# A change to a kernel

A Trainium2 kernel in Tile for eight cores. Each change is traced through the code before it is run; then its result is given, and at the end why.

## The inputs

From the reference program:

~~~python
kernel_name = 'mk_prb_d1_jaxref_r8_14e9fd'
_drawn_inputs = setup_float32
def setup_float32(seed: int=0):
    np.random.seed(seed)
    _w = jnp.asarray
    def _L0_attn_setup():
        import jax, jax.numpy as jnp
        import numpy as np
        B, T = (4, 256)
        D_MODEL = 128
        N_HEADS = 8
        HEAD_DIM = 32
        KV_LRANK = 64
        def _orthogonalize_per_head(w):
            chunks = w.reshape(N_HEADS, HEAD_DIM, D_MODEL)
            def ns(m):
                A = m @ m.T
                Bm = 1.5 * jnp.eye(HEAD_DIM, dtype=m.dtype) - 0.5 * A
                return Bm @ m
            return jax.vmap(ns)(chunks).reshape(w.shape)
        key = jax.random.key(0)
        ks = jax.random.split(key, 6)
        def lin(k, out_dim, in_dim):
            bound = 1.0 / np.sqrt(in_dim)
            return jax.random.uniform(k, (out_dim, in_dim), jnp.float32, -bound, bound)
        Wq = _orthogonalize_per_head(lin(ks[0], N_HEADS * HEAD_DIM, D_MODEL))
        return {'x': jax.random.normal(ks[1], (B, T, D_MODEL), jnp.float32), 'Wq': Wq, 'Wkv_down': lin(ks[2], KV_LRANK, D_MODEL), 'Wk_up': lin(ks[3], N_HEADS * HEAD_DIM, KV_LRANK), 'Wv_up': lin(ks[4], N_HEADS * HEAD_DIM, KV_LRANK), 'Wo': lin(ks[5], D_MODEL, N_HEADS * HEAD_DIM)}
    _L0_attn_in = _L0_attn_setup()
    def _L0_ffn_setup():
        import jax, jax.numpy as jnp
        import numpy as np
        TOP_K = 2
        key = jax.random.key(0)
        ks = jax.random.split(key, 5)
        B, T, D, F, E = (2, 256, 128, 512, 8)
        x = jax.random.normal(ks[0], (B, T, D), dtype=jnp.float32)
        router_w = jax.random.normal(ks[1], (D, E + 1), dtype=jnp.float32) * 0.02
        router_b = jax.random.normal(ks[2], (E + 1,), dtype=jnp.float32) * 0.02
        w1 = jax.random.normal(ks[3], (E, D, F), dtype=jnp.float32) * 0.02
        w2 = jax.random.normal(ks[4], (E, F, D), dtype=jnp.float32) * 0.02
        return {'x': x, 'router_w': router_w, 'router_b': router_b, 'w1': w1, 'w2': w2}
    _L0_ffn_in = _L0_ffn_setup()
    _d = {'L0_attn_x': _L0_attn_in['x'], 'L0_attn_Wq': _L0_attn_in['Wq'], 'L0_attn_Wkv_down': _L0_attn_in['Wkv_down'], 'L0_attn_Wk_up': _L0_attn_in['Wk_up'], 'L0_attn_Wv_up': _L0_attn_in['Wv_up'], 'L0_attn_Wo': _L0_attn_in['Wo'], 'L0_ffn_router_w': _L0_ffn_in['router_w'], 'L0_ffn_router_b': _L0_ffn_in['router_b'], 'L0_ffn_w1': _L0_ffn_in['w1'], 'L0_ffn_w2': _L0_ffn_in['w2']}
    _x0 = _d['L0_attn_x']
    _d['L0_attn_x'] = jax.random.normal(jax.random.fold_in(jax.random.key(0), 1), (4, 1024, 128), dtype=_x0.dtype)
    del _x0
    return _d
def setup_float32(seed=0):
    import zlib
    import numpy as np
    out = dict(_drawn_inputs(seed))
    spreads = {}
    factors = {'L0_attn_Wq': 7.567,
     'L0_attn_Wkv_down': 7.632,
     'L0_attn_Wk_up': 7.562,
     'L0_attn_Wv_up': 6.046,
     'L0_attn_Wo': 6.062,
     'L0_ffn_router_b': 36.296,
     'L0_ffn_w1': 45.68,
     'L0_ffn_w2': 41.517,
     'L0_ffn_router_w': 8.0}
    for name, (base, spread) in spreads.items():
        noise = np.random.default_rng([zlib.crc32(name.encode()), seed]).standard_normal(out[name].shape)
        drawn = base * np.exp(spread * noise) if base else spread * noise
        out[name] = jnp.asarray(drawn.astype(out[name].dtype))
    for name, factor in factors.items():
        out[name] = (out[name] * factor).astype(out[name].dtype)
    return out
def setup_inputs():
    return {k: jnp.asarray(v).astype(jnp.bfloat16) for k, v in setup_float32(0).items()}
~~~

## The kernel

This version passes the check below. Lines that stand in the diff are not repeated here, as marked.

~~~python
from concourse import mybir
import concourse.bass as bass
from concourse.masks import make_identity
dt = mybir.dt
AF = mybir.ActivationFunctionType
ALU = mybir.AluOpType
AX = mybir.AxisListType
F32, BF, FH = dt.float32, dt.bfloat16, dt.float16
SCALE = 32 ** -0.5
EULER = 2.718281828459045
def input_shard_spec():
    return {"L0_attn_x": (("core_a", "core_b"), None, None)}
def kernel(tc, ins, outs):
    nc = tc.nc
    out = outs[0]
    x = ins["L0_attn_x"]
    PE, ACT, DVE, POOL, SP = nc.tensor, nc.scalar, nc.vector, nc.gpsimd, nc.sync
# ... lines 18 to 297 stand in the diff
            cc.remote_dma_broadcast_einops(every[:], res[:].rearrange("p n d -> p (n d)"), remote_sem=recv, repeat="R p f -> S p R f")
            cc.wait_inc(recv, 16, acquire=[every[:]])
        SP.dma_start(out=out.rearrange("b (h p n) d -> p (b h) (n d)", h=2, p=128, n=4), in_=every[:])
~~~

## The check

Each version is built for the chip and then run in the instruction-level simulator with its race detector on. The run must end, and the outputs must be finite and agree with the reference within bounds. A version can fail by a data race, a semaphore race, a deadlock, NaN or inf, wrong values, a read of memory that it has not written, or a refusal by the build. The simulator fills memory that was never written with NaN and refuses most reads of bytes that still belong to an earlier tile. Tile gives a tile its slot at its first write; tiles of one tag take their slots in the order in which the code first writes them, while other ready work may be reordered; a deadlock over slots is found when the kernel is built. The race detector takes semaphore waits and drains, with what follows from them, as order. Queue order serves between TensorE's matmuls and transposes, except in the row-tile case below; on another engine it does not order a compute instruction's write after an earlier compute instruction's read, whatever the distance. It also counts as data races, when nothing orders them, two engines on one PSUM bank and 32-partition quadrant, reads included; two matmuls from different row tiles of one tiling mode into one bank and quadrant; and two Pool instructions in which different Q7 cores both read or both write the same 16 partitions, the cores being counted from each operand's start partition. A wait on an engine's compute instruction covers its earlier compute instructions. Most reads of SBUF or PSUM bytes last written under another tensor's name are refused, padding included.

## Change 1, to the kernel above

~~~diff
--- before.py
+++ after.py
@@ -18,280 +18,384 @@
     pid = nc.partition_id()
     half = pid % 2
     with tc.tile_pool(name="sb", bufs=1) as sb, \
-         tc.tile_pool(name="pp", bufs=6) as pp, \
-         tc.tile_pool(name="big", bufs=3, space=bass.MemoryType.PSUM) as big, \
+         tc.tile_pool(name="pp", bufs=16) as pp, \
+         tc.tile_pool(name="psE", bufs=2, space=bass.MemoryType.PSUM) as psE, \
+         tc.tile_pool(name="psS", bufs=3, space=bass.MemoryType.PSUM) as psS, \
          tc.tile_pool(name="one", bufs=1, space=bass.MemoryType.PSUM) as one:
-        def ps(shape, dtype, name):
-            return big.tile(shape, dtype, name=name, tag="big")
+        def pE(shape, dtype, name):
+            return psE.tile(shape, dtype, name=name, tag="E")
+        def pS(shape, dtype, name):
+            return psS.tile(shape, dtype, name=name, tag="S")
+        xv = x[0].rearrange("(h p n) d -> h p n d", h=2, p=128, n=4)
         x_all = sb.tile([128, 8, 128], BF, name="x_all")
-        xv = x[0].rearrange("(h p n) d -> p h n d", h=2, p=128, n=4)
-        SP.dma_start(out=x_all[:, 0:4, :], in_=xv[:, 0])
-        SP.dma_start(out=x_all[:, 4:8, :], in_=xv[:, 1])
-        wq_r = sb.tile([128, 2, 128], BF, name="wq_r")
-        ACT.dma_start(out=wq_r[:], in_=ins["L0_attn_Wq"].rearrange("(j p) d -> p j d", p=128))
-        wkd = sb.tile([64, 128], BF, name="wkd")
-        ACT.dma_start(out=wkd[:], in_=ins["L0_attn_Wkv_down"][:, :])
+        SP.dma_start(out=x_all[:, 0:4, :], in_=xv[bass.ds(half, 1)].rearrange("h p n d -> p (h n) d"))
         wku_r = sb.tile([128, 2, 64], BF, name="wku_r")
         ACT.dma_start(out=wku_r[:], in_=ins["L0_attn_Wk_up"].rearrange("(j p) d -> p j d", p=128))
         wvu_r = sb.tile([128, 2, 64], BF, name="wvu_r")
         ACT.dma_start(out=wvu_r[:], in_=ins["L0_attn_Wv_up"].rearrange("(j p) d -> p j d", p=128))
-        w1 = sb.tile([128, 8, 512], BF, name="w1")
-        w1v = ins["L0_ffn_w1"].rearrange("e d f -> d e f")
-        SP.dma_start(out=w1[:, 0:2, :], in_=w1v[:, 0:2])
+        SP.dma_start(out=x_all[:, 4:8, :], in_=xv[bass.ds(1 - half, 1)].rearrange("h p n d -> p (h n) d"))
+        wkd = sb.tile([64, 128], BF, name="wkd")
+        SP.dma_start(out=wkd[:], in_=ins["L0_attn_Wkv_down"][:, :])
+        wq_r = sb.tile([128, 2, 128], BF, name="wq_r")
+        SP.dma_start(out=wq_r[:], in_=ins["L0_attn_Wq"].rearrange("(j p) d -> p j d", p=128))
         rw = sb.tile([128, 9], BF, name="rw")
         SP.dma_start(out=rw[:], in_=ins["L0_ffn_router_w"][:, :])
         rb = sb.tile([1, 9], BF, name="rb")
         SP.dma_start(out=rb[:], in_=ins["L0_ffn_router_b"].rearrange("(a e) -> a e", a=1))
-        SP.dma_start(out=w1[:, 2:5, :], in_=w1v[:, 2:5])
-        SP.dma_start(out=w1[:, 5:8, :], in_=w1v[:, 5:8])
+        w1 = sb.tile([128, 8, 512], BF, name="w1")
+        w1v = ins["L0_ffn_w1"].rearrange("e d f -> d e f")
+        for e in range(0, 8, 2):
+            SP.dma_start(out=w1[:, e:e + 2, :], in_=w1v[:, e:e + 2])
+        wo_r = sb.tile([128, 256], BF, name="wo_r")
+        SP.dma_start(out=wo_r[:], in_=ins["L0_attn_Wo"][:, :])
         w2 = sb.tile([128, 8, 4, 128], BF, name="w2")
         w2v = ins["L0_ffn_w2"].rearrange("e (p c) d -> p e c d", c=4)
         SP.dma_start(out=w2[:, 0:4], in_=w2v[:, 0:4])
         SP.dma_start(out=w2[:, 4:8], in_=w2v[:, 4:8])
-        wo_r = sb.tile([128, 256], BF, name="wo_r")
-        SP.dma_start(out=wo_r[:], in_=ins["L0_attn_Wo"][:, :])
-        idb = sb.tile([128, 128], BF, name="idb")
-        make_identity(nc, idb[:])
-        idh = sb.tile([128, 128], FH, name="idh")
-        DVE.tensor_copy(idh[:], idb[:])
-        ones = sb.tile([128, 128], BF, name="ones")
-        POOL.memset(ones[:], 1.0)
-        wqT = sb.tile([128, 4, 128], FH, name="wqT")
-        POOL.memset(wqT[:], 0.0)
-        wkT = sb.tile([128, 4, 128], FH, name="wkT")
-        POOL.memset(wkT[:], 0.0)
-        kb = sb.tile([128, 1], F32, name="kb")
-        POOL.memset(kb[:], 0.0)
-        POOL.memset(kb[32:33, :], 1.0)
-        POOL.memset(kb[96:97, :], 1.0)
-        nm = sb.tile([128, 4, 4, 128], FH, name="nm")
-        POOL.memset(nm[:], 0.0)
-        ebase = sb.tile([128, 4, 9], F32, name="ebase")
-        POOL.memset(ebase[:], EULER)
-        mhalf = sb.tile([128, 8], F32, name="mhalf")
-        POOL.memset(mhalf[:], -0.5)
-        iot = sb.tile([128, 9], F32, name="iot")
-        POOL.iota(iot[:], [[1, 9]], base=0, channel_multiplier=0, allow_small_or_imprecise_dtypes=True)
-        ACT.preload_act_table(AF.Gelu)
-        t0 = ps([128, 256], BF, "t0")
-        for j in range(2):
-            PE.transpose(t0[:, j * 128:(j + 1) * 128], wq_r[:, j, :], idb[:])
-        ACT.activation(wqT[:].rearrange("d p (h w) -> d p h w", h=2)[:, :, :, 0:32],
-                       t0[:].rearrange("d (p h w) -> d p h w", p=4, h=2), AF.Copy, scale=SCALE)
-        t1 = ps([64, 512], BF, "t1")
-        for j in range(2):
-            PE.transpose(t1[:, j * 128:(j + 1) * 128], wku_r[:, j, :], idb[:])
-            PE.transpose(t1[:, 256 + j * 128:256 + (j + 1) * 128], wvu_r[:, j, :], idb[:])
-        wkvT = sb.tile([64, 512], BF, name="wkvT")
-        ACT.copy(wkvT[:], t1[:])
-        t2 = ps([128, 512], F32, "t2")
-        PE.matmul(t2[:], wkd[:], wkvT[:], start=True, stop=True)
-        ACT.copy(wkT[:].rearrange("d p (h w) -> d p h w", h=2)[:, :, :, 0:32],
-                 t2[:, 0:256].rearrange("d (p h w) -> d p h w", p=4, h=2))
-        wvT = sb.tile([128, 256], FH, name="wvT")
-        ACT.copy(wvT[:], t2[:, 256:512])
-        st = sb.tile([128, 8, 6], F32, name="st")
-        mv = sb.tile([128, 8, 2], F32, name="mv")
-        for n in range(8):
-            DVE.bn_stats(st[:, n, :], x_all[:, n, :])
-        for n in range(8):
-            DVE.bn_aggr(mv[:, n, :], st[:, n, :])
-        ve = sb.tile([128, 8], F32, name="ve")
-        DVE.tensor_scalar(ve[:], mv[:, :, 1], 1e-5, None, ALU.add)
-        rstd = sb.tile([128, 8], F32, name="rstd")
-        POOL.tensor_tensor(rstd[:], ve[:], mhalf[:], ALU.pow)
-        xn = sb.tile([128, 8, 128], FH, name="xn")
-        for n in range(8):
-            DVE.tensor_scalar(xn[:, n, :], x_all[:, n, :], mv[:, n, 0:1], rstd[:, n:n + 1], ALU.subtract, ALU.mult)
-        xnT = sb.tile([128, 1024], FH, name="xnT")
-        for g in range(2):
-            t3 = ps([128, 512], FH, "t3")
+        with tc.manual_schedule(engines={mybir.EngineType.PE, mybir.EngineType.Activation, mybir.EngineType.DVE, mybir.EngineType.Pool}):
+            wz = sb.tile([128, 512], BF, name="wz")
+            DVE.memset(wz[:], 0.0)
+            idb = sb.tile([128, 128], BF, name="idb")
+            make_identity(nc, idb[:])
+            ACT.preload_act_table_set("natural_log_exp_and_others")
+            epsb = sb.tile([128, 1], F32, name="epsb")
+            DVE.memset(epsb[:], 1e-5)
+            ones = sb.tile([128, 128], BF, name="ones")
+            POOL.memset(ones[:], 1.0)
+            wqT = sb.tile([128, 4, 128], FH, name="wqT")
+            DVE.memset(wqT[:], 0.0)
+            wkT = sb.tile([128, 4, 128], FH, name="wkT")
+            DVE.memset(wkT[:], 0.0)
+            idh = sb.tile([128, 128], FH, name="idh")
+            POOL.tensor_copy(idh[:], idb[:])
+            kb = sb.tile([128, 1], F32, name="kb")
+            POOL.memset(kb[:], 0.0)
+            POOL.memset(kb[32:33, :], 1.0)
+            POOL.memset(kb[96:97, :], 1.0)
+            iot = sb.tile([128, 9], F32, name="iot")
+            POOL.iota(iot[:], [[1, 9]], base=0, channel_multiplier=0, allow_small_or_imprecise_dtypes=True)
+            v = sb.tile([128, 8, 8, 33], FH, name="v")
+            POOL.memset(v[:, :, :, 32:33], 1.0)
+            nm = sb.tile([128, 4, 4, 128], FH, name="nm")
+            tw = pE([128, 1024], F32, "tw")
+            for i in range(9):
+                PE.matmul(tw[:, 0:512], wz[:, 0:128], wz[:], start=True, stop=True)
+            t1 = pS([64, 512], BF, "t1")
+            for j in range(2):
+                PE.transpose(t1[:, j * 128:(j + 1) * 128], wku_r[:, j, :], idb[:])
+                PE.transpose(t1[:, 256 + j * 128:256 + (j + 1) * 128], wvu_r[:, j, :], idb[:])
+            wkvT = sb.tile([64, 512], BF, name="wkvT")
+            ACT.copy(wkvT[:], t1[:])
+            st = sb.tile([128, 8, 6], F32, name="st")
+            mv = sb.tile([128, 8, 2], F32, name="mv")
+            rstd = sb.tile([128, 8], F32, name="rstd")
+            lv = sb.tile([128, 8], F32, name="lv")
+            nmr = sb.tile([128, 8], F32, name="nmr")
+            xn = sb.tile([128, 8, 128], FH, name="xn")
+            xnT = sb.tile([128, 1024], FH, name="xnT")
+            xq = xnT[:, 0:512]
+            def stats(g):
+                for n in range(4 * g, 4 * g + 4):
+                    DVE.bn_stats(st[:, n, :], x_all[:, n, :])
+            def aggr(g):
+                for n in range(4 * g, 4 * g + 4):
+                    DVE.bn_aggr(mv[:, n, :], st[:, n, :])
+            def root(g):
+                s_ = slice(4 * g, 4 * g + 4)
+                ACT.activation(lv[:, s_], mv[:, s_, 1], AF.Ln, bias=epsb[:])
+                ACT.activation(rstd[:, s_], lv[:, s_], AF.Exp, scale=-0.5)
+            def xn_dve(n):
+                DVE.tensor_scalar(xn[:, n, :], x_all[:, n, :], mv[:, n, 0:1], rstd[:, n:n + 1], ALU.subtract, ALU.mult)
+            def xn_act(n):
+                ACT.activation(xn[:, n, :], x_all[:, n, :], AF.Identity, bias=nmr[:, n:n + 1], scale=rstd[:, n:n + 1])
+            def mknmr(g):
+                s_ = slice(4 * g, 4 * g + 4)
+                DVE.scalar_tensor_tensor(nmr[:, s_], mv[:, s_, 0], -1.0, rstd[:, s_], ALU.mult, ALU.mult)
+            def xpose(g):
+                t3 = pS([128, 512], FH, "t3")
+                for n in range(4):
+                    PE.transpose(t3[:, n * 128:(n + 1) * 128], xn[:, g * 4 + n, :], idh[:])
+                DVE.tensor_copy(xnT[:, g * 512:(g + 1) * 512], t3[:])
+            stats(0)
+            aggr(0)
+            root(0)
+            t4 = pS([128, 512], BF, "t4")
             for n in range(4):
-                PE.transpose(t3[:, n * 128:(n + 1) * 128], xn[:, g * 4 + n, :], idh[:])
-            (DVE.tensor_copy if g == 0 else ACT.copy)(xnT[:, g * 512:(g + 1) * 512], t3[:])
-        xq = sb.tile([128, 512], FH, name="xq")
-        DVE.tensor_copy(xq[:], xnT[:, bass.ds(half * 512, 512)])
-        qT, kT = [], []
-        v = sb.tile([128, 8, 256], FH, name="v")
-        def proj_qk(p):
-            tq = ps([128, 512], F32, "tq")
-            PE.matmul(tq[:], wqT[:, p, :], xq[:], start=True, stop=True)
-            q = sb.tile([128, 512], FH, name=f"qT{p}")
-            DVE.tensor_copy(q[:], tq[:])
-            qT.append(q)
-            tk = ps([128, 1024], F32, "tk")
-            for c in range(2):
-                PE.matmul(tk[:, c * 512:(c + 1) * 512], wkT[:, p, :], xnT[:, c * 512:(c + 1) * 512], start=True, stop=True)
-            k = sb.tile([128, 1024], FH, name=f"kT{p}")
-            if p == 0:
-                ACT.activation(k[:], tk[:], AF.Identity, bias=kb[:])
-            else:
-                DVE.tensor_scalar(k[:], tk[:], kb[:], None, ALU.add)
-            kT.append(k)
-        def proj_v(g):
-            tv = ps([128, 4, 256], F32, "tv")
+                PE.transpose(t4[:, n * 128:(n + 1) * 128], x_all[:, n, :], idb[:])
+            xrT = sb.tile([128, 512], BF, name="xrT")
+            DVE.tensor_copy(xrT[:], t4[:])
+            stats(1)
+            t0 = pE([128, 256], BF, "t0")
+            for j in range(2):
+                PE.transpose(t0[:, j * 128:(j + 1) * 128], wq_r[:, j, :], idb[:])
+            t2 = pS([128, 512], F32, "t2")
+            PE.matmul(t2[:], wkd[:], wkvT[:], start=True, stop=True)
+            t5 = pS([128, 6, 16], F32, "t5")
             for n in range(4):
-                PE.matmul(tv[:, n, :], xnT[:, (4 * g + n) * 128:(4 * g + n + 1) * 128], wvT[:], start=True, stop=True)
-            DVE.tensor_copy(v[:, 4 * g:4 * g + 4, :], tv[:])
-        hT = sb.tile([128, 8, 4, 512], BF, name="hT")
-        def ffn1(e, c2):
-            th = ps([128, 2, 512], F32, "th")
-            for i in range(2):
-                c = c2 * 2 + i
-                PE.matmul(th[:, i, :], w1[:, e, :].rearrange("d (p c) -> d c p", c=4)[:, c, :], xq[:], start=True, stop=True)
-            ACT.activation(hT[:, e, 2 * c2:2 * c2 + 2, :], th[:], AF.Gelu)
-        mx = sb.tile([128, 4, 2, 4, 2], F32, name="mx")
-        qA = {}
-        def smax(p, n, c):
-            tS = ps([128, 2, 512], F32, "tS")
-            for h in range(2):
-                PE.matmul(tS[:, h, :], qT[p][64 * h:64 * h + 64, n * 128:(n + 1) * 128],
-                          kT[p][64 * h:64 * h + 64, c * 512:(c + 1) * 512], start=True, stop=True)
-            DVE.tensor_reduce(mx[:, p, c, n, :], tS[:], AX.X, ALU.max, negate=True)
-        def fin_max(p):
-            DVE.tensor_tensor(nm[:, p].rearrange("q n (a b) -> q n a b", a=2)[:, :, :, 32], mx[:, p, 0], mx[:, p, 1], ALU.min)
-            tm = ps([128, 512], FH, "tm")
+                PE.matmul(t5[:, n, 0:9], xrT[:, n * 128:(n + 1) * 128], rw[:], start=True, stop=True)
+            PE.matmul(t5[:, 4, 0:9], ones[:], rw[:], start=True, stop=True)
+            PE.matmul(t5[:, 5, 0:9], ones[0:1, :], rb[:], start=True, stop=True)
+            mknmr(0)
+            xn_act(1)
+            xn_dve(0)
+            xn_dve(2)
+            xn_dve(3)
+            ACT.activation(wqT[:].rearrange("d p (h w) -> d p h w", h=2)[:, :, :, 0:32],
+                           t0[:].rearrange("d (p h w) -> d p h w", p=4, h=2), AF.Copy, scale=SCALE)
+            ACT.copy(wkT[:].rearrange("d p (h w) -> d p h w", h=2)[:, :, :, 0:32],
+                     t2[:, 0:256].rearrange("d (p h w) -> d p h w", p=4, h=2))
+            wvT = sb.tile([128, 256], FH, name="wvT")
+            aggr(1)
+            root(1)
+            lg = sb.tile([128, 6, 9], F32, name="lg")
+            DVE.tensor_copy(lg[:], t5[:, :, 0:9])
+            xpose(0)
+            qT, kT, qA, Pt, avt = {}, {}, {}, {}, {}
+            hT = sb.tile([128, 8, 4, 512], BF, name="hT")
+            mx = sb.tile([128, 4, 2, 4, 2], F32, name="mx")
+            woT = sb.tile([64, 4, 128], FH, name="woT")
+            G = sb.tile([128, 8, 512], BF, name="G")
+            def proj_q(p):
+                tq = pS([128, 512], F32, "tq")
+                PE.matmul(tq[:], wqT[:, p, :], xq, start=True, stop=True)
+                qT[p] = sb.tile([128, 512], FH, name=f"qT{p}")
+                DVE.tensor_copy(qT[p][:], tq[:])
+            def proj_k(p, c):
+                if c == 0:
+                    kT[p] = sb.tile([128, 1024], FH, name=f"kT{p}")
+                tk = pS([128, 512], F32, "tk")
+                PE.matmul(tk[:], wkT[:, p, :], xnT[:, c * 512:(c + 1) * 512], start=True, stop=True)
+                ACT.activation(kT[p][:, c * 512:(c + 1) * 512], tk[:], AF.Identity, bias=kb[:])
+            def proj_kk(p):
+                kT[p] = sb.tile([128, 1024], FH, name=f"kT{p}")
+                tk = pE([128, 1024], F32, "tk")
+                for c in range(2):
+                    PE.matmul(tk[:, c * 512:(c + 1) * 512], wkT[:, p, :], xnT[:, c * 512:(c + 1) * 512], start=True, stop=True)
+                ACT.activation(kT[p][:], tk[:], AF.Identity, bias=kb[:])
+            def proj_v(g):
+                tv = pE([128, 4, 256], F32, "tv")
+                for n in range(4):
+                    PE.matmul(tv[:, n, :], xnT[:, (4 * g + n) * 128:(4 * g + n + 1) * 128], wvT[:], start=True, stop=True)
+                ACT.copy(v[:, 4 * g:4 * g + 4, :, 0:32], tv[:].rearrange("k n (h w) -> k n h w", w=32))
+            def ffn1(e, c2):
+                th = pE([128, 2, 512], F32, "th")
+                for i in range(2):
+                    c = c2 * 2 + i
+                    PE.matmul(th[:, i, :], w1[:, e, :].rearrange("d (p c) -> d c p", c=4)[:, c, :], xq, start=True, stop=True)
+                ACT.activation(hT[:, e, 2 * c2:2 * c2 + 2, :], th[:], AF.Gelu)
+            def smax(p, n, c):
+                tS = [pS([128, 512], F32, "tS") for _ in range(2)]
+                for h in range(2):
+                    PE.matmul(tS[h][:], qT[p][64 * h:64 * h + 64, n * 128:(n + 1) * 128],
+                              kT[p][64 * h:64 * h + 64, c * 512:(c + 1) * 512], start=True, stop=True)
+                for h in range(2):
+                    DVE.tensor_reduce(mx[:, p, c, n, h:h + 1], tS[h][:], AX.X, ALU.max, negate=True)
+            def fin_max(p):
+                DVE.tensor_tensor(nm[:, p].rearrange("q n (a b) -> q n a b", a=2)[:, :, :, 32], mx[:, p, 0], mx[:, p, 1], ALU.min)
+                tm = pS([128, 512], F32, "tm")
+                PE.matmul(tm[:], wqT[:, p, :], xq, start=True, stop=False, skip_group_check=True)
+                for n in range(4):
+                    PE.matmul(tm[:, n * 128:(n + 1) * 128], nm[:, p, n, :], idh[:], start=False, stop=True, skip_group_check=True)
+                qA[p] = sb.tile([128, 512], FH, name=f"qA{p}")
+                DVE.tensor_copy(qA[p][:], tm[:])
+            acc = one.tile([128, 4, 128], F32, name="acc")
+            first = [True]
+            def acc_mm(n, lhsT, rhs, stop=False):
+                PE.matmul(acc[:, n, :], lhsT, rhs, start=first[0], stop=stop, skip_group_check=True)
+                first[0] = False
+            def expu(p, kt):
+                tE = pE([128, 2, 512], F32, "tE")
+                for h in range(2):
+                    PE.matmul(tE[:, h, :], kT[p][64 * h:64 * h + 64, kt * 128:(kt + 1) * 128],
+                              qA[p][64 * h:64 * h + 64, :], start=True, stop=True)
+                P = pp.tile([128, 2, 512], BF, name="P")
+                ACT.activation(P[:], tE[:], AF.Exp)
+                Pt[p, kt] = P
+            def avmm(p, kt):
+                if kt == 0:
+                    avt[p] = pS([128, 4, 2, 33], F32, "av")
+                P = Pt[p, kt]
+                for n in range(4):
+                    for h in range(2):
+                        PE.matmul(avt[p][:, n, h, :], P[:, h, n * 128:(n + 1) * 128], v[:, kt, 2 * p + h, :],
+                                  start=(kt == 0 and n == 0 and h == 0), stop=(kt == 7), skip_group_check=True)
+            at_ = {}
+            def norm1(p):
+                a = avt[p]
+                R = sb.tile([128, 4, 2], F32, name=f"R{p}")
+                DVE.reciprocal(R[:], a[:, :, :, 32])
+                at = sb.tile([128, 4, 2, 32], FH, name=f"at{p}")
+                DVE.tensor_tensor(at[:], a[:, :, :, 0:32], R[:].unsqueeze(3).to_broadcast([128, 4, 2, 32]), ALU.mult)
+                at_[p] = at
+            def norm2(p):
+                tt = pS([64, 512], FH, "tt")
+                for n in range(4):
+                    PE.transpose(tt[:, n * 128:(n + 1) * 128], at_[p][:, n].rearrange("q h w -> q (h w)"), idh[:])
+                aT = sb.tile([64, 512], FH, name=f"aT{p}")
+                DVE.tensor_copy(aT[:], tt[:])
+                at_[p] = aT
+            def norm3(p):
+                for n in range(4):
+                    acc_mm(n, at_[p][:, n * 128:(n + 1) * 128], woT[:, p, :], stop=(p == 3))
+            def ffn2(i):
+                e, c = divmod(i, 4)
+                for n in range(4):
+                    acc_mm(n, hT[:, e, c, n * 128:(n + 1) * 128], w2[:, e, c, :])
+            proj_k(0, 0)
+            proj_q(0)
+            b49 = [128, 4, 9]
+            T49 = lambda nm_: sb.tile(b49, F32, name=nm_)
+            lo, l1, l2, l3, u, ex, g1, g2, g = [T49(q) for q in ("lo", "l1", "l2", "l3", "u", "ex", "g1", "g2", "g")]
+            POOL.tensor_tensor(l1[:], lg[:, 4:5, :].to_broadcast(b49), mv[:, 0:4, 0:1].to_broadcast(b49), ALU.mult)
+            POOL.tensor_tensor(l2[:], lg[:, 0:4, :], l1[:], ALU.subtract)
+            POOL.tensor_tensor(l3[:], l2[:], rstd[:, 0:4].unsqueeze(2).to_broadcast(b49), ALU.mult)
+            POOL.tensor_tensor(lo[:], l3[:], lg[:, 5:6, :].to_broadcast(b49), ALU.add)
+            m8 = sb.tile([128, 4, 8], F32, name="m8")
+            i8 = sb.tile([128, 4, 8], dt.uint32, name="i8")
+            i8f = sb.tile([128, 4, 2], F32, name="i8f")
+            zs = sb.tile([128, 4], F32, name="zs")
             for n in range(4):
-                PE.transpose(tm[:, n * 128:(n + 1) * 128], nm[:, p, n, :], idh[:])
-            a = sb.tile([128, 512], FH, name=f"qA{p}")
-            DVE.tensor_tensor(a[:], tm[:], qT[p][:], ALU.add)
-            qA[p] = a
-        acc = one.tile([128, 4, 128], F32, name="acc")
-        first = [True]
-        def acc_mm(n, lhsT, rhs, stop=False):
-            PE.matmul(acc[:, n, :], lhsT, rhs, start=first[0], stop=stop, skip_group_check=True)
-            first[0] = False
-        av = one.tile([128, 512], F32, name="av")
-        pend = {}
-        def expu(p, kt):
-            tE = ps([128, 2, 512], F32, "tE")
-            for h in range(2):
-                PE.matmul(tE[:, h, :], kT[p][64 * h:64 * h + 64, kt * 128:(kt + 1) * 128],
-                          qA[p][64 * h:64 * h + 64, :], start=True, stop=True)
-            P = pp.tile([128, 2, 512], BF, name="P")
-            ACT.activation(P[:], tE[:], AF.Exp)
-            for h in range(2):
-                PE.matmul(av[32 * h:32 * h + 32, :], ones[:, 0:32], P[:, h, :], start=kt == 0, stop=kt == 7, skip_group_check=True)
-            for h in range(2):
-                PE.matmul(av[64 + 32 * h:96 + 32 * h, :], v[:, kt, 64 * p + 32 * h:64 * p + 32 * h + 32], P[:, h, :],
-                          start=kt == 0, stop=kt == 7, skip_group_check=True)
-        woT = sb.tile([128, 4, 128], BF, name="woT")
-        R = sb.tile([128, 512], F32, name="R")
-        def norm(p):
-            DVE.reciprocal(R[64:128, :], av[0:64, :])
-            a = pp.tile([128, 512], BF, name="aT")
-            DVE.tensor_tensor(a[64:128, :], av[64:128, :], R[64:128, :], ALU.mult)
+                DVE.max(m8[:, n, :], lo[:, n, :])
+            POOL.tensor_tensor(u[:], lo[:], m8[:, :, 0:1].to_broadcast(b49), ALU.subtract)
+            ACT.activation(ex[:], u[:], AF.Exp)
+            ACT.preload_act_table(AF.Gelu)
             for n in range(4):
-                acc_mm(n, a[64:128, n * 128:(n + 1) * 128], woT[64:128, p, :], stop=(p == 3))
-        proj_qk(0)
-        ffn1(0, 0)
-        smax(0, 0, 0)
-        ffn1(0, 1)
-        smax(0, 0, 1)
-        t4 = ps([128, 1024], BF, "t4")
-        for n in range(8):
-            PE.transpose(t4[:, n * 128:(n + 1) * 128], x_all[:, n, :], idb[:])
-        xrT = sb.tile([128, 512], BF, name="xrT")
-        DVE.tensor_copy(xrT[:], t4[:, bass.ds(half * 512, 512)])
-        t5 = ps([128, 6, 16], F32, "t5")
-        for n in range(4):
-            PE.matmul(t5[:, n, 0:9], xrT[:, n * 128:(n + 1) * 128], rw[:], start=True, stop=True)
-        PE.matmul(t5[:, 4, 0:9], ones[:], rw[:], start=True, stop=True)
-        PE.matmul(t5[:, 5, 0:9], ones[0:1, :], rb[:], start=True, stop=True)
-        lg = sb.tile([128, 6, 9], F32, name="lg")
-        DVE.tensor_copy(lg[:], t5[:, :, 0:9])
-        mq = sb.tile([128, 4, 2], F32, name="mq")
-        DVE.tensor_scalar(mq[:, :, 0], mv[:, bass.ds(half * 4, 4), 0], -1.0, None, ALU.mult)
-        DVE.tensor_copy(mq[:, :, 1], rstd[:, bass.ds(half * 4, 4)])
-        lo = sb.tile([128, 4, 9], F32, name="lo")
-        for n in range(4):
-            DVE.scalar_tensor_tensor(lo[:, n, :], lg[:, 4, :], mq[:, n, 0:1], lg[:, n, :], ALU.mult, ALU.add)
-        for n in range(4):
-            DVE.scalar_tensor_tensor(lo[:, n, :], lo[:, n, :], mq[:, n, 1:2], lg[:, 5, :], ALU.mult, ALU.add)
-        lm = sb.tile([128, 4], F32, name="lm")
-        DVE.tensor_reduce(lm[:], lo[:], AX.X, ALU.max)
-        DVE.tensor_tensor(lo[:], lo[:], lm[:].unsqueeze(2).to_broadcast([128, 4, 9]), ALU.subtract)
-        pe_ = sb.tile([128, 4, 9], F32, name="pe_")
-        POOL.tensor_tensor(pe_[:], ebase[:], lo[:], ALU.pow)
-        psum_ = sb.tile([128, 4], F32, name="psum_")
-        DVE.tensor_reduce(psum_[:], pe_[:], AX.X, ALU.add)
-        DVE.reciprocal(psum_[:], psum_[:])
-        m8 = sb.tile([128, 4, 8], F32, name="m8")
-        i8 = sb.tile([128, 4, 8], dt.uint32, name="i8")
-        for n in range(4):
-            DVE.max(m8[:, n, :], lo[:, n, :])
-            DVE.max_index(i8[:, n, :], m8[:, n, :], lo[:, n, :])
-        i8f = sb.tile([128, 4, 2], F32, name="i8f")
-        DVE.tensor_copy(i8f[:], i8[:, :, 0:2])
-        g = sb.tile([128, 4, 9], F32, name="g")
-        g2 = sb.tile([128, 4, 9], F32, name="g2")
-        ib = iot[:].unsqueeze(1).to_broadcast([128, 4, 9])
-        DVE.tensor_tensor(g[:], ib, i8f[:, :, 0:1].to_broadcast([128, 4, 9]), ALU.is_equal)
-        DVE.tensor_tensor(g2[:], ib, i8f[:, :, 1:2].to_broadcast([128, 4, 9]), ALU.is_equal)
-        DVE.tensor_tensor(g[:], g[:], g2[:], ALU.add)
-        DVE.tensor_tensor(g[:], g[:], pe_[:], ALU.mult)
-        DVE.tensor_tensor(g[:], g[:], psum_[:].unsqueeze(2).to_broadcast([128, 4, 9]), ALU.mult)
-        gb = sb.tile([128, 4, 8], BF, name="gb")
-        DVE.tensor_copy(gb[:], g[:, :, 0:8])
-        t6 = ps([8, 512], BF, "t6")
-        for n in range(4):
-            PE.transpose(t6[:, n * 128:(n + 1) * 128], gb[:, n, :], idb[:])
-        gT = sb.tile([8, 512], BF, name="gT")
-        DVE.tensor_copy(gT[:], t6[:])
-        gdram = nc.dram_tensor("gdram", [8, 512], BF)
-        SP.dma_start(out=gdram[:, :], in_=gT[:])
-        G = sb.tile([128, 8, 512], BF, name="G")
-        SP.dma_start(out=G[:], in_=gdram[:, :].flatten().rearrange("(a n) -> a n", a=1).to_broadcast([128, 4096]).rearrange("p (e t) -> p e t", e=8))
-        base = sb.tile([128, 4, 128], F32, name="base")
-        xqt = sb.tile([128, 4, 128], BF, name="xqt")
-        xnq = sb.tile([128, 4, 128], FH, name="xnq")
-        POOL.tensor_copy(xqt[:], x_all[:, bass.ds(half * 4, 4), :])
-        POOL.tensor_copy(xnq[:], xn[:, bass.ds(half * 4, 4), :])
-        POOL.tensor_tensor(base[:], xnq[:], g[:, :, 8:9].to_broadcast([128, 4, 128]), ALU.mult)
-        POOL.tensor_tensor(base[:], base[:], xqt[:], ALU.add)
-        def gate(e):
-            for c in range(4):
-                POOL.tensor_tensor(hT[:, e, c, :], hT[:, e, c, :], G[:, e, :], ALU.mult)
-        def ffn2(e):
-            for c in range(4):
-                for n in range(4):
-                    acc_mm(n, hT[:, e, c, n * 128:(n + 1) * 128], w2[:, e, c, :])
-        t7 = ps([128, 512], BF, "t7")
-        for p in range(4):
-            PE.transpose(t7[64:128, p * 128:(p + 1) * 128], wo_r[:, 64 * p:64 * p + 64], idb[:])
-        DVE.tensor_copy(woT[64:128].rearrange("a p d -> a (p d)"), t7[64:128, :])
-        units = [(p, n, c) for p in range(4) for n in range(4) for c in range(2)]
-        fu = [(e, c2) for e in range(8) for c2 in range(2)]
-        ui = 2
-        def next_max():
-            nonlocal ui
-            if ui >= 32:
-                return
-            if ui // 8 == len(qT):
-                proj_qk(ui // 8)
-            smax(*units[ui])
-            ui += 1
-            if ui % 8 == 0:
-                fin_max(ui // 8 - 1)
-        gate(0)
-        for fi in range(2, 16):
-            ffn1(*fu[fi])
-            if fi % 2 == 1:
-                gate(fu[fi][0])
-            next_max()
-        proj_v(0)
-        proj_v(1)
-        fe = 0
-        for p in range(4):
-            for kt in range(8):
-                next_max()
-                expu(p, kt)
-                if kt % 4 == 3 and fe < 8:
-                    ffn2(fe)
-                    fe += 1
-            norm(p)
-        res = sb.tile([128, 4, 128], BF, name="res")
-        DVE.tensor_tensor(res[:], acc[:], base[:], ALU.add)
+                DVE.max_index(i8[:, n, :], m8[:, n, :], lo[:, n, :])
+            xn_dve(4)
+            xn_dve(5)
+            xn_dve(6)
+            xn_dve(7)
+            smax(0, 0, 0)
+            xpose(1)
+            proj_k(0, 1)
+            ffn1(0, 0)
+            DVE.tensor_copy(i8f[:], i8[:, :, 0:2])
+            ib = iot[:].unsqueeze(1).to_broadcast(b49)
+            DVE.tensor_reduce(zs[:], ex[:], AX.X, ALU.add)
+            DVE.tensor_tensor(g1[:], ib, i8f[:, :, 0:1].to_broadcast(b49), ALU.is_equal)
+            DVE.tensor_tensor(g2[:], ib, i8f[:, :, 1:2].to_broadcast(b49), ALU.is_equal)
+            DVE.reciprocal(zs[:], zs[:])
+            POOL.tensor_tensor(g1[:], g1[:], g2[:], ALU.add)
+            POOL.tensor_tensor(g1[:], ex[:], g1[:], ALU.mult)
+            POOL.tensor_tensor(g[:], g1[:], zs[:].unsqueeze(2).to_broadcast(b49), ALU.mult)
+            gb = sb.tile([128, 4, 8], BF, name="gb")
+            POOL.tensor_copy(gb[:], g[:, :, 0:8])
+            POOL.memset(nm[:, 0], 0.0)
+            POOL.memset(nm[:, 1:4], 0.0)
+            smax(0, 1, 0)
+            ACT.copy(wvT[:], t2[:, 256:512])
+            def gates():
+                t6 = pS([8, 512], BF, "t6")
+                for n in range(4):
+                    PE.transpose(t6[:, n * 128:(n + 1) * 128], gb[:, n, :], idb[:])
+                gT = sb.tile([8, 512], BF, name="gT")
+                DVE.tensor_copy(gT[:], t6[:])
+                gdram = nc.dram_tensor("gdram", [8, 512], BF)
+                SP.dma_start(out=gdram[:, :], in_=gT[:])
+                SP.dma_start(out=G[:], in_=gdram[:, :].flatten().rearrange("(a n) -> a n", a=1).to_broadcast([128, 4096]).rearrange("p (e t) -> p e t", e=8))
+            def wout():
+                t7 = pS([64, 512], BF, "t7")
+                for p in range(4):
+                    PE.transpose(t7[:, p * 128:(p + 1) * 128], wo_r[:, 64 * p:64 * p + 64], idb[:])
+                DVE.tensor_copy(woT[:].rearrange("a p d -> a (p d)"), t7[:])
+            alane = [("g", e, c2) for e in range(8) for c2 in range(2)][1:] + [("x", p, kt) for p in range(4) for kt in range(8)]
+            alane.insert(2, ("k", 1))
+            alane.insert(7, ("k", 2))
+            alane.insert(10, ("v", 0))
+            alane.insert(12, ("v", 1))
+            alane.insert(16, ("k", 3))
+            dlane = [(0, n, 0) for n in range(2, 4)] + [(0, n, 1) for n in range(4)]
+            for p in range(1, 4):
+                dlane += [(p, n, c) for n in range(4) for c in range(2)]
+            tA, tD = 0.0, 0.0
+            ai, di = 0, 0
+            gated = set()
+            av_todo = []
+            f2 = 0
+            gq = []
+            gates_done = False
+            def flush_gates():
+                while gq and gates_done:
+                    e = gq.pop(0)
+                    for c2 in range(2):
+                        POOL.tensor_tensor(hT[:, e, 2 * c2:2 * c2 + 2, :], hT[:, e, 2 * c2:2 * c2 + 2, :],
+                                           G[:, e, :].unsqueeze(1).to_broadcast([128, 2, 512]), ALU.mult)
+            sdone = {0: 2, 1: 0, 2: 0, 3: 0}
+            fin = {}
+            def filler():
+                nonlocal f2, tD
+                if av_todo:
+                    av_todo.pop(0)()
+            while ai < len(alane) or di < len(dlane):
+                flush_gates()
+                can_a = ai < len(alane)
+                if can_a and alane[ai][0] == "x" and alane[ai][1] not in fin:
+                    can_a = False
+                if can_a and alane[ai][0] == "x":
+                    tA = max(tA, fin[alane[ai][1]] + 1.0)
+                if can_a and (tA <= tD or di >= len(dlane)):
+                    it = alane[ai]
+                    ai += 1
+                    if it[0] == "g":
+                        ffn1(it[1], it[2])
+                        tA += 0.93
+                        if it[2] == 1:
+                            gq.append(it[1])
+                    elif it[0] == "k":
+                        proj_kk(it[1])
+                        tA += 1.0
+                    elif it[0] == "v":
+                        proj_v(it[1])
+                        tA += 0.95
+                    else:
+                        _, p, kt = it
+                        expu(p, kt)
+                        tA += 0.93
+                        if p == 3:
+                            if kt > 0:
+                                avmm(p, kt - 1)
+                        elif kt == 7:
+                            av_todo += [lambda p=p, i=i: (avmm(p, 2 * i), avmm(p, 2 * i + 1)) for i in range(4)]
+                            av_todo += [lambda p=p: norm1(p), lambda p=p: norm2(p), lambda p=p: norm3(p)]
+                        if f2 < 32 and (p > 0 or kt > 3):
+                            ffn2(f2)
+                            f2 += 1
+                        filler()
+                else:
+                    p, n, c = dlane[di]
+                    if p not in qT:
+                        proj_q(p)
+                        tD += 0.6
+                    smax(p, n, c)
+                    tD += 1.2
+                    di += 1
+                    sdone[p] += 1
+                    if sdone[p] == 8:
+                        fin_max(p)
+                        tD += 0.8
+                        fin[p] = tD
+                    if di == 1:
+                        gates()
+                        gates_done = True
+                        tD += 0.4
+                    if di == 6:
+                        wout()
+                        tD += 0.4
+                    filler()
+            while av_todo:
+                filler()
+            while f2 < 32:
+                ffn2(f2)
+                f2 += 1
+            avmm(3, 7)
+            norm1(3)
+            norm2(3)
+            norm3(3)
+            base = sb.tile([128, 4, 128], F32, name="base")
+            POOL.tensor_tensor(base[:], xn[:, 0:4], g[:, :, 8:9].to_broadcast([128, 4, 128]), ALU.mult)
+            POOL.tensor_tensor(base[:], base[:], x_all[:, 0:4], ALU.add)
+            res = sb.tile([128, 4, 128], BF, name="res")
+            DVE.tensor_tensor(res[:], acc[:], base[:], ALU.add)
         every = sb.tile([128, 8, 512], BF, name="every")
         with tc.collective(replica_groups=[list(range(8))], shared_outs=[every[:]], sems=1) as cc:
             (recv,) = cc.sems
~~~

### Trace

1. Inventory, in diff order.
 - Pools: `pp` goes from 6 to 16 buffers. PSUM becomes `psE` (tag E, 2), `psS` (tag S, 3) and `one` (1).
 - Loads: `x_all` is now filled own half first through `xv[bass.ds(half, 1)]` and `1 - half`. The weight loads are reordered.
 - A `tc.manual_schedule` block fixes the order of PE, ACT, DVE and Pool. New are the `wz`/`tw` warm-up, and Ln/Exp for `rstd`.
 - `v` becomes [128,8,8,33] with a ones column, and `av` becomes a tag-S tile with queries on partitions.
 - Max rows are added into `tm` by accumulating matmuls. The router moves to Pool and ACT Exp.
 - A Python two-lane list (`alane`, `dlane`) with `av_todo` replaces the old loops. The collective tail is unchanged.

2. PSUM space. The largest E tile is [128,1024] F32, 4096 bytes or two banks; twice that is four. S tiles are at most 2048 bytes, so three banks. `acc` is 4*128*4 = 2048 bytes, one bank. The sum is exactly eight. The largest SBUF items are hT 32 KiB, `pp` 16*2 = 32 KiB, and w1, w2, G and every at 8 KiB each. The total stays far below the limit.

3. Own-half reordering. Token = h*512+p*4+n. `x_all[:,0:4]` now holds this core's queries, so `xq = xnT[:, 0:512]`, `mv[:, 0:4]` and `xn[:, 0:4]` agree without a dynamic slice. Keys are swapped by halves on odd cores, but `kT` and `v` both come from `xnT` in the same order and there is no mask. The sums are unchanged. The merge `(h n)` has h of size 1, so the shape is [128,4,128] on both sides.

4. Do the tag-S slots lock up around `t2`, which stays alive until `ACT.copy(wvT[:], t2[:, 256:512])`? First writes are t1(0), t4(1), t2(2), t5 (0, after the `wkvT` copy), t3 (1, after the `xrT` copy). Then tk takes 0 after `DVE.tensor_copy(lg[:], ...)`, and tq takes 1 after the `xnT` copy. A strict rotation would demand slot 2 for tk while `t2`'s last read sits later on ACT, behind tk's own Identity. Slots come from a free pool, so slots 0 and 1 serve. smax(0,0,0) takes both, after tk's ACT read and tq's DVE read. t3 of xpose(1) and tk(0,1) follow the two reductions. smax(0,1,0) takes both again, and then `wvT` frees slot 2.

5. Does any engine order contradict this? DVE reaches `xn_dve(4..7)` before the reductions of smax(0,0,0), and these need only `root(1)`, which ACT issues before the first tk Identity. ACT's `ex` waits on Pool `u`, which waits on `DVE.max`, which waits on `lo`. Those need `lg`, `mv` and `rstd`, all earlier. No cycle appears.

6. Does the lane loop use a `kT[p]` before it exists? After inserts `alane` is 01, 10, k1, 11, 20, 21, 30, k2, 31, 40, v0, 41, v1, 50, 51, 60, k3, 61, 70, 71, then the x items. First trips: A 0.93; D 1.6 with `gates()`; A 1.86; D 2.8; k1 at 2.86. D reaches di=6 at 7.6; `fin[0]` = 8.4, and `wout()` brings tD to 8.8. k2 comes next at tA 7.58. smax(1,..) starts after that, with `kT[1]` set. smax(2,..) starts eight units later, and k3 is issued well before smax(3,..). For the last trips, x of p=3 waits for `fin[3]`, set when `dlane` ends. Either lane can always advance.

7. Is a gate emitted before its ffn2? All ffn1 precede the first x item. `flush_gates()` runs at each loop top once di=1 set `gates_done`, so all eight experts are gated on Pool before `ffn2(0)`. `woT` is written at di=6, before any `norm3`. Both `proj_v` precede every `avmm`.

8. Slots with `av` alive. For p of 0 to 2, `avt[p]` holds one S slot while smax needs two and `fin_max` one: 3 of 3. Seven todo entries drain one per trip, and at least eight expu trips separate the refills. For p=3, `avmm(3,0)` at kt=1 allocates `avt[3]` while `avt[2]` may live; smax has ended by then, and `norm2(2)`'s `tt` comes after `norm1(2)` anyway. At most three are needed.
 `P` tiles: eight of one p are pending when two are consumed per trip and one is added, so 16 slots suffice.

9. Accumulation flags. In `avmm`, `start` is true only for kt=0, n=0, h=0. That clears the whole bank on all four quadrants, and the other seven 33-column outputs then find clear bits and overwrite, later ones adding. The Trainium skill's PSUM page states this as a valid idiom for disjoint columns. The tile is 4*2*33*4 = 1056 bytes, inside one bank. `tm` starts with all 512 columns and then adds four 128-column pieces. `acc` starts once through `first[0]`, set in call order, which is PE order here; `norm3(3)` is last.

10. Row tiles. smax h=0 and h=1 read partitions 0 and 64, so they are different row tiles; `tS` is now two tiles, hence two banks. In `expu`, `tE[:, h, :]` is 2048 bytes per h, again separate banks. The woT products moved to partitions 0:64, so `acc` takes K=64 and K=128 products that both start at row 0. TensorE queue order serves there.

11. Values. `nm` column 32 of each half becomes row 32/96 of `tm`, where `wqT`'s zero columns leave zero, and `kb` makes `kT` rows 32/96 equal 1. So exp(score - max) holds. `v[:, :, :, 32:33]` of ones gives the denominator in column 32. `norm1` divides with one PSUM input and one SBUF input. `at` is transposed [128,64] to [64,128], matching `woT[:, p, :]`.
 Router: (x·rw - mean·sum)·rstd + rb, then Exp(lo - max)/sum: the same function. `rstd` = exp(-0.5·ln(var+1e-5)) has small error.

12. First reads. `wqT` and `wkT` are memset before their partial copies. `nm` is wholly memset by two Pool instructions before `fin_max`. `nmr` is written for 0:4 only when `xn_act(1)` reads it. `tw` is written in half and never read. `v`'s columns 0:32 and 32 are both written. `hT`, `G` and `lg` are written in full.

13. Operand rules. Pool touches only SBUF in the new lines, `lg`, `mv`, `rstd`, `ex`, `hT`, `xn` among them. Transposes write their input dtype (`tt` FH, `t7` BF). `ACT.activation(..., AF.Ln, bias=epsb[:])` takes a [128,1] operand. Ln and Exp share the named set, and the Gelu set is loaded only after `ex`. The Trainium skill does not say how the schedule block itself is built.

14. Weighing. No certain fault was found. The riskiest new access is the tag-S first write of tk in `proj_k(0, 0)` with `t2` still alive; `DVE.tensor_copy(lg[:], t5[:, :, 0:9])` closes it by freeing a slot. If slots rotated strictly, a build deadlock would come first. The forecast is a pass.

Verdict before the run: it passes the check (chance of passing: 75 in 100).

### Result

The version passed the check.

## Why change 1 passed

A near version read memory that it had not written, or went out of bounds:

~~~text
concourse.bass_interp.WorkerFailure: Worker process crashed during simulation: 1 (exit code 1), 2 (exit code 1), 3 (exit code 1), 4 (exit code 1), 5 (exit code 1), 6 (exit code 1), 7 (exit code 1), 8 (exit code 1)
Worker 1 raised RuntimeError: Attempt to read data for sbuf tensor G_252 (id: 41) accessed memory that's uninitialized
(The other workers' errors are in this exception's `raised`, and on stderr.)
~~~

From that version to this one:

~~~diff
--- before.py
+++ after.py
@@ -313,5 +313,12 @@
             av_todo = []
             f2 = 0
-            step = 0
+            gq = []
+            gates_done = False
+            def flush_gates():
+                while gq and gates_done:
+                    e = gq.pop(0)
+                    for c2 in range(2):
+                        POOL.tensor_tensor(hT[:, e, 2 * c2:2 * c2 + 2, :], hT[:, e, 2 * c2:2 * c2 + 2, :],
+                                           G[:, e, :].unsqueeze(1).to_broadcast([128, 2, 512]), ALU.mult)
             sdone = {0: 2, 1: 0, 2: 0, 3: 0}
             fin = {}
@@ -321,4 +328,5 @@
                     av_todo.pop(0)()
             while ai < len(alane) or di < len(dlane):
+                flush_gates()
                 can_a = ai < len(alane)
                 if can_a and alane[ai][0] == "x" and alane[ai][1] not in fin:
@@ -333,8 +341,5 @@
                         tA += 0.93
                         if it[2] == 1:
-                            e = it[1]
-                            for c2 in range(2):
-                                POOL.tensor_tensor(hT[:, e, 2 * c2:2 * c2 + 2, :], hT[:, e, 2 * c2:2 * c2 + 2, :],
-                                                   G[:, e, :].unsqueeze(1).to_broadcast([128, 2, 512]), ALU.mult)
+                            gq.append(it[1])
                     elif it[0] == "k":
                         proj_kk(it[1])
@@ -372,4 +377,5 @@
                     if di == 1:
                         gates()
+                        gates_done = True
                         tD += 0.4
                     if di == 6:
~~~

The easiest place to break was the first gating multiply, which reads `G`. `alane` starts with ("g", 0, 1). At tA = tD = 0 the test `tA <= tD` sends that item out first, and its `it[2] == 1` makes expert 0 due for gating. `gates()`, the only writer of `G`, is called later, in the other branch, when `di == 1`.

The near version issued the Pool multiply on the spot, so its read of `G` stood in the code before any write. Tile derives dependencies from the accesses in traced order, so an earlier read gets no wait on a later write. Its message says the same: a read of sbuf tensor `G_252` "accessed memory that's uninitialized". It does not name the instruction, but only the gating multiplies read `G`, and only expert 0's stand before `gates()`.

Here the item only does `gq.append(it[1])`, and `while gq and gates_done` holds it until `gates()` has been called. Expert 0 is then gated at the next loop top, after the DMA into `G` in the code. All ffn1 items precede the x items, and `flush_gates()` runs at each loop top, so every expert is gated before `ffn2(0)` reads `hT`.

The rule that decides it comes from the check: no read of memory the version has not written.

On a chip. No chip run of this version is shown, and a pass in the simulator leaves that open.

The trace in hindsight. Step 7 decided it: it names `gates_done` and places the gating of all eight experts before `ffn2(0)`. Its question was gate before ffn2, though; that `G` is written before the first gate was only implied, and step 12 says `G` is "written in full" without giving the order. The riskiest access named in step 14 was the tag-S slot of tk; the near version shows that the `G` read was a closer danger. The recount of step 6 agrees: 0.93, 1.6, 1.86, 2.8, 2.86, then 7.6, 8.4 and 8.8. The result settles the doubts in steps 4 and 13: the slots with `t2` alive caused no deadlock, and the schedule block builds.

To carry over. When a Python work list decides the order in which instructions are emitted, run its first trips by hand and check that the call that writes a buffer (here `gates()` for `G`) comes before the first emitted read of it.
